# Double-buffering the query-rotation scratch in the second-layer attention head, with the pair-sum buffer reused for the cosine products

A Trainium2 kernel in raw Bass, reviewed for correctness before it was run.

## The reference

~~~python
import numpy as np
import jax
import jax.numpy as jnp
def _softmax(x, axis=-1):
    return jax.nn.softmax(x, axis=axis)
def _gelu(x):
    return jax.nn.gelu(x, approximate=True)
def _silu(x):
    return jax.nn.silu(x)
def _sigmoid(x):
    return jax.nn.sigmoid(x)
def _layernorm(x, axis=-1, eps=1e-05):
    m = jnp.mean(x, axis=axis, keepdims=True)
    v = jnp.var(x, axis=axis, keepdims=True)
    return (x - m) / jnp.sqrt(v + eps)
def _scatter_add(tgt, idx, src, axis=0):
    return tgt.at[idx].add(src)
def _segment_sum(src, seg, n):
    return jax.ops.segment_sum(src, seg, n)
kernel_name = 'mk_flamingo_gated_d2_seqx_r8_7550d1'
def setup_inputs(seed: int=0):
    np.random.seed(seed)
    _w = jnp.asarray
    def _rec_inputs():
        import jax
        import jax.numpy as jnp
        _rk = jax.random.key(seed)
        x = 7.22e-05 + 1 * jax.random.normal(jax.random.fold_in(_rk, 1), (32, 100, 256), jnp.float32)
        _lenS = 100 - jax.random.randint(jax.random.fold_in(_rk, 7), (32,), 0, max(1, 100 // 4) + 1, jnp.int32)
        _lenS2 = 1444 - jax.random.randint(jax.random.fold_in(_rk, 8), (32,), 0, max(1, 1444 // 4) + 1, jnp.int32)
        _ctx_512P = jax.random.normal(jax.random.fold_in(_rk, 11), (32, 16, 64), jnp.float32)
        _ctx_512c = jax.random.dirichlet(jax.random.fold_in(_rk, 511), 0.3 * jnp.ones((16,), jnp.float32), (32, 1444))
        _ctx_512t = jnp.einsum('bsk,bkd->bsd', _ctx_512c, _ctx_512P)
        _ctx_512t = _ctx_512t * jax.lax.rsqrt(jnp.mean(jnp.square(_ctx_512t)) + 1e-12) * 0.953939
        ctx_512 = -0.000514642 + 1.00011 * (_ctx_512t + 0.3 * jax.random.normal(jax.random.fold_in(_rk, 611), (32, 1444, 64), jnp.float32))
        _g = jax.random.normal(jax.random.fold_in(_rk, 9001), (2, 2), jnp.float32)
        _g = jnp.sign(_g) * jnp.maximum(jnp.abs(_g), 1.0) + (_g == 0) * 1.0
        g_xattn = _g[0]
        g_ffn = _g[1]
        return (x, ctx_512, g_xattn, g_ffn)
    x, ctx_512, g_xattn, g_ffn = _rec_inputs()
    def _L0_xattn_setup():
        import jax, jax.numpy as jnp
        import numpy as np
        B, S, H, NH, L = (2, 256, 256, 16, 64)
        HD = H // NH
        key = jax.random.key(seed)
        k1, k2, k3, k4, k5 = jax.random.split(key, 5)
        scale = 0.02
        return {'q': jax.random.normal(k1, (B, S, H), dtype=jnp.float32), 'latent_kv': jax.random.normal(k2, (B, S, L), dtype=jnp.float32), 'Wq': jax.random.normal(k3, (H, H), dtype=jnp.float32) * scale, 'Wkv_expand': jax.random.normal(k4, (2 * H, L), dtype=jnp.float32) * scale, 'Wout': jax.random.normal(k5, (H, H), dtype=jnp.float32) * scale}
    _L0_xattn_all = _L0_xattn_setup()
    _L0_xattn_in = {k: v for k, v in _L0_xattn_all.items() if k in ('Wq', 'Wkv_expand', 'Wout')}
    del _L0_xattn_all
    def _L0_ffn_setup():
        import jax, jax.numpy as jnp
        import numpy as np
        HIDDEN = 256
        INTER = 176
        N_EXPERTS = 8
        TOP_K = 2
        BSZ, SEQ = (1, 256)
        key = jax.random.key(seed)
        k1, k2, k3, k4, k5 = jax.random.split(key, 5)
        scale_h = 1.0 / np.sqrt(HIDDEN)
        scale_i = 1.0 / np.sqrt(INTER)
        return {'hidden_states': jax.random.normal(k1, (BSZ, SEQ, HIDDEN), dtype=jnp.float32), 'router_w': jax.random.uniform(k2, (N_EXPERTS, HIDDEN), jnp.float32, -scale_h, scale_h), 'w_gate': jax.random.uniform(k3, (N_EXPERTS, INTER, HIDDEN), jnp.float32, -scale_h, scale_h), 'w_up': jax.random.uniform(k4, (N_EXPERTS, INTER, HIDDEN), jnp.float32, -scale_h, scale_h), 'w_down': jax.random.uniform(k5, (N_EXPERTS, HIDDEN, INTER), jnp.float32, -scale_i, scale_i)}
    _L0_ffn_all = _L0_ffn_setup()
    _L0_ffn_in = {k: v for k, v in _L0_ffn_all.items() if k in ('router_w', 'w_gate', 'w_up', 'w_down')}
    del _L0_ffn_all
    def _L1_xattn_setup():
        import jax, jax.numpy as jnp
        import numpy as np
        B, S, L = (2, 128, 128)
        DIM_Q, H, K, D_C, D_CQ, R = (256, 16, 128, 64, 192, 64)
        def _rope_tables(length, dim):
            inv = 1.0 / 10000.0 ** (jnp.arange(0, dim, 2, dtype=jnp.float32) / dim)
            f = jnp.arange(length, dtype=jnp.float32)[:, None] * inv[None, :]
            sin = jnp.repeat(jnp.sin(f), 2, axis=-1)
            cos = jnp.repeat(jnp.cos(f), 2, axis=-1)
            return (sin, cos)
        def _rotate_half(x):
            half = x.shape[-1] // 2
            return jnp.concatenate([-x[..., half:], x[..., :half]], axis=-1)
        def _apply_rope(x, sin, cos):
            return x * cos + _rotate_half(x) * sin
        key = jax.random.key(seed)
        ks = jax.random.split(key, 8)
        return {'hidden_q': jax.random.normal(ks[0], (B, S, DIM_Q), jnp.float32), 'kv_c': jax.random.normal(ks[1], (B, L, D_C), jnp.float32), 'Wq': jax.random.normal(ks[2], (H * K, DIM_Q), jnp.float32) / np.sqrt(DIM_Q).astype(np.float32), 'w_kc_q': jax.random.normal(ks[3], (H, K, D_CQ), jnp.float32) / np.sqrt(K).astype(np.float32), 'w_kc_kv': jax.random.normal(ks[4], (H, K, D_C), jnp.float32) / np.sqrt(K).astype(np.float32), 'W_qr': jax.random.normal(ks[5], (H, D_CQ, R), jnp.float32) / np.float32(np.sqrt(D_CQ) * np.sqrt(R)), 'W_kr': jax.random.normal(ks[6], (H, D_C, R), jnp.float32) / np.sqrt(D_C).astype(np.float32), 'Wo': jax.random.normal(ks[7], (DIM_Q, H * K), jnp.float32) / np.sqrt(H * K).astype(np.float32)}
    _L1_xattn_all = _L1_xattn_setup()
    _L1_xattn_in = {k: v for k, v in _L1_xattn_all.items() if k in ('Wq', 'w_kc_q', 'w_kc_kv', 'W_qr', 'W_kr', 'Wo')}
    del _L1_xattn_all
    def _L1_ffn_setup():
        import jax, jax.numpy as jnp
        import numpy as np
        B, S, D, F = (4, 256, 256, 1024)
        EPS = 1e-05
        def activation_quant(x):
            scale = 127.0 / jnp.clip(jnp.max(jnp.abs(x), axis=-1, keepdims=True), EPS, None)
            return jnp.clip(jnp.round(x * scale), -128.0, 127.0) / scale
        def weight_quant(w):
            scale = 1.0 / jnp.clip(jnp.mean(jnp.abs(w)), EPS, None)
            return jnp.clip(jnp.round(w * scale), -1.0, 1.0) / scale
        def bitlinear(x, w, b):
            xq = activation_quant(x)
            wq = weight_quant(w)
            return jnp.einsum('bsd,fd->bsf', xq, wq) + b
        def layernorm(x, gamma, beta):
            mu = jnp.mean(x, axis=-1, keepdims=True)
            var = jnp.var(x, axis=-1, keepdims=True)
            return (x - mu) * jax.lax.rsqrt(var + EPS) * gamma + beta
        key = jax.random.key(seed)
        ks = jax.random.split(key, 7)
        return {'x': jax.random.normal(ks[0], (B, S, D), dtype=jnp.float32), 'w1': jax.random.normal(ks[1], (F, D), dtype=jnp.float32) * D ** (-0.5), 'b1': jax.random.normal(ks[2], (F,), dtype=jnp.float32) * 0.01, 'gamma': jnp.ones((F,), dtype=jnp.float32), 'beta': jnp.zeros((F,), dtype=jnp.float32), 'w2': jax.random.normal(ks[3], (D, F), dtype=jnp.float32) * F ** (-0.5), 'b2': jax.random.normal(ks[4], (D,), dtype=jnp.float32) * 0.01}
    _L1_ffn_all = _L1_ffn_setup()
    _L1_ffn_in = {k: v for k, v in _L1_ffn_all.items() if k in ('w1', 'b1', 'gamma', 'beta', 'w2', 'b2')}
    del _L1_ffn_all
    return {'x': x, 'ctx_512': ctx_512, 'g_xattn': g_xattn, 'g_ffn': g_ffn, 'L0_xattn_Wq': _L0_xattn_in['Wq'], 'L0_xattn_Wkv_expand': _L0_xattn_in['Wkv_expand'], 'L0_xattn_Wout': _L0_xattn_in['Wout'], 'L0_ffn_router_w': _L0_ffn_in['router_w'], 'L0_ffn_w_gate': _L0_ffn_in['w_gate'], 'L0_ffn_w_up': _L0_ffn_in['w_up'], 'L0_ffn_w_down': _L0_ffn_in['w_down'], 'L1_xattn_Wq': _L1_xattn_in['Wq'], 'L1_xattn_w_kc_q': _L1_xattn_in['w_kc_q'], 'L1_xattn_w_kc_kv': _L1_xattn_in['w_kc_kv'], 'L1_xattn_W_qr': _L1_xattn_in['W_qr'], 'L1_xattn_W_kr': _L1_xattn_in['W_kr'], 'L1_xattn_Wo': _L1_xattn_in['Wo'], 'L1_ffn_w1': _L1_ffn_in['w1'], 'L1_ffn_b1': _L1_ffn_in['b1'], 'L1_ffn_gamma': _L1_ffn_in['gamma'], 'L1_ffn_beta': _L1_ffn_in['beta'], 'L1_ffn_w2': _L1_ffn_in['w2'], 'L1_ffn_b2': _L1_ffn_in['b2']}
def reference(x, ctx_512, g_xattn, g_ffn, L0_xattn_Wq, L0_xattn_Wkv_expand, L0_xattn_Wout, L0_ffn_router_w, L0_ffn_w_gate, L0_ffn_w_up, L0_ffn_w_down, L1_xattn_Wq, L1_xattn_w_kc_q, L1_xattn_w_kc_kv, L1_xattn_W_qr, L1_xattn_W_kr, L1_xattn_Wo, L1_ffn_w1, L1_ffn_b1, L1_ffn_gamma, L1_ffn_beta, L1_ffn_w2, L1_ffn_b2):
    import jax
    import jax.numpy as jnp
    def _L0_xattn_ref(q, latent_kv, Wq, Wkv_expand, Wout):
        import jax, jax.numpy as jnp
        import numpy as np
        B, S, H, NH, L = (2, 256, 256, 16, 64)
        HD = H // NH
        b, sq, _ = q.shape
        sk = latent_kv.shape[1]
        qp = q @ Wq.T
        kv = latent_kv @ Wkv_expand.T
        k, v = jnp.split(kv, 2, axis=-1)
        qh = qp.reshape(b, sq, NH, HD).transpose(0, 2, 1, 3)
        kh = k.reshape(b, sk, NH, HD).transpose(0, 2, 1, 3)
        vh = v.reshape(b, sk, NH, HD).transpose(0, 2, 1, 3)
        inv_sqrt_d = 1.0 / jnp.sqrt(jnp.float32(HD))
        scores = jnp.einsum('bhqd,bhkd->bhqk', qh, kh) * inv_sqrt_d
        causal = jnp.tril(jnp.ones((sq, sk), dtype=bool))
        scores = jnp.where(causal, scores, jnp.finfo(scores.dtype).min)
        attn = jax.nn.softmax(scores, axis=-1)
        out = jnp.einsum('bhqk,bhkd->bhqd', attn, vh)
        out = out.transpose(0, 2, 1, 3).reshape(b, sq, H)
        return out @ Wout.T
    def _L0_ffn_ref(hidden_states, router_w, w_gate, w_up, w_down):
        import jax, jax.numpy as jnp
        import numpy as np
        HIDDEN = 256
        INTER = 176
        N_EXPERTS = 8
        TOP_K = 2
        BSZ, SEQ = (1, 256)
        B, S, H = hidden_states.shape
        x = hidden_states.reshape(-1, H)
        T = x.shape[0]
        logits = jnp.einsum('th,eh->te', x.astype(jnp.float32), router_w.astype(jnp.float32))
        probs = jax.nn.softmax(logits, axis=-1)
        scores, topk_idx = jax.lax.top_k(probs, TOP_K)
        topk_w = scores / (jnp.sum(scores, axis=-1, keepdims=True) + 1e-20)
        g = jnp.einsum('th,eih->tei', x, w_gate)
        u = jnp.einsum('th,eih->tei', x, w_up)
        act = jax.nn.silu(g) * u
        y = jnp.einsum('tei,ehi->teh', act, w_down)
        comb = jnp.zeros((T, N_EXPERTS), x.dtype).at[jnp.arange(T)[:, None], topk_idx].set(topk_w.astype(x.dtype))
        out = jnp.einsum('te,teh->th', comb, y)
        return out.reshape(B, S, H)
    def _L1_xattn_ref(hidden_q, kv_c, Wq, w_kc_q, w_kc_kv, W_qr, W_kr, Wo):
        import jax, jax.numpy as jnp
        import numpy as np
        B, S, L = (2, 128, 128)
        DIM_Q, H, K, D_C, D_CQ, R = (256, 16, 128, 64, 192, 64)
        def _rope_tables(length, dim):
            inv = 1.0 / 10000.0 ** (jnp.arange(0, dim, 2, dtype=jnp.float32) / dim)
            f = jnp.arange(length, dtype=jnp.float32)[:, None] * inv[None, :]
            sin = jnp.repeat(jnp.sin(f), 2, axis=-1)
            cos = jnp.repeat(jnp.cos(f), 2, axis=-1)
            return (sin, cos)
        def _rotate_half(x):
            half = x.shape[-1] // 2
            return jnp.concatenate([-x[..., half:], x[..., :half]], axis=-1)
        def _apply_rope(x, sin, cos):
            return x * cos + _rotate_half(x) * sin
        Bv, Sv, _ = hidden_q.shape
        _, Lv, _ = kv_c.shape
        q_hk = (hidden_q @ Wq.T).reshape(Bv, Sv, H, K)
        q_big = jnp.einsum('bshk,hkq->bshq', q_hk, w_kc_q)
        sin_q, cos_q = _rope_tables(Sv, D_CQ)
        q_big = _apply_rope(q_big, sin_q[None, :, None, :], cos_q[None, :, None, :])
        sin_k, cos_k = _rope_tables(Lv, D_C)
        kv_r = _apply_rope(kv_c, sin_k[None], cos_k[None])
        q_r = jnp.einsum('bshq,hqr->bhsr', q_big, W_qr)
        k_r = jnp.einsum('bld,hdr->bhlr', kv_r, W_kr)
        scores = jnp.einsum('bhsr,bhlr->bhsl', q_r, k_r)
        attn = jax.nn.softmax(scores, axis=-1)
        ctx_c = jnp.einsum('bhsl,bld->bhsd', attn, kv_r)
        ctx_lat = jnp.einsum('bhsd,hkd->bhsk', ctx_c, w_kc_kv)
        ctx = ctx_lat.transpose(0, 2, 1, 3).reshape(Bv, Sv, H * K)
        return ctx @ Wo.T
    def _L1_ffn_ref(x, w1, b1, gamma, beta, w2, b2):
        import jax, jax.numpy as jnp
        import numpy as np
        B, S, D, F = (4, 256, 256, 1024)
        EPS = 1e-05
        def activation_quant(x):
            scale = 127.0 / jnp.clip(jnp.max(jnp.abs(x), axis=-1, keepdims=True), EPS, None)
            return jnp.clip(jnp.round(x * scale), -128.0, 127.0) / scale
        def weight_quant(w):
            scale = 1.0 / jnp.clip(jnp.mean(jnp.abs(w)), EPS, None)
            return jnp.clip(jnp.round(w * scale), -1.0, 1.0) / scale
        def bitlinear(x, w, b):
            xq = activation_quant(x)
            wq = weight_quant(w)
            return jnp.einsum('bsd,fd->bsf', xq, wq) + b
        def layernorm(x, gamma, beta):
            mu = jnp.mean(x, axis=-1, keepdims=True)
            var = jnp.var(x, axis=-1, keepdims=True)
            return (x - mu) * jax.lax.rsqrt(var + EPS) * gamma + beta
        h = bitlinear(x, w1, b1)
        h = jax.nn.gelu(h, approximate=False)
        h = layernorm(h, gamma, beta)
        return bitlinear(h, w2, b2)
    x = x + jnp.tanh(g_xattn[0]) * _L0_xattn_ref(_layernorm(x, axis=-1), ctx_512, L0_xattn_Wq, L0_xattn_Wkv_expand, L0_xattn_Wout)
    x = x + jnp.tanh(g_ffn[0]) * _L0_ffn_ref(_layernorm(x, axis=-1), L0_ffn_router_w, L0_ffn_w_gate, L0_ffn_w_up, L0_ffn_w_down)
    x = x + jnp.tanh(g_xattn[1]) * _L1_xattn_ref(_layernorm(x, axis=-1), ctx_512, L1_xattn_Wq, L1_xattn_w_kc_q, L1_xattn_w_kc_kv, L1_xattn_W_qr, L1_xattn_W_kr, L1_xattn_Wo)
    x = x + jnp.tanh(g_ffn[1]) * _L1_ffn_ref(_layernorm(x, axis=-1), L1_ffn_w1, L1_ffn_b1, L1_ffn_gamma, L1_ffn_beta, L1_ffn_w2, L1_ffn_b2)
    return x
_drawn_inputs = setup_inputs
def setup_inputs(seed=0):
    import zlib
    import numpy as np
    out = dict(_drawn_inputs(seed))
    spreads = {'g_ffn': (-1.0, 0.2), 'L1_ffn_gamma': (1.0, 0.2), 'L1_ffn_beta': (0.0, 0.1)}
    factors = {'L0_xattn_Wq': 50.435, 'L1_ffn_b1': 4.82, 'L1_ffn_b2': 8.0}
    for name, (base, spread) in spreads.items():
        noise = np.random.default_rng([zlib.crc32(name.encode()), seed]).standard_normal(out[name].shape)
        drawn = base * np.exp(spread * noise) if base else spread * noise
        out[name] = jnp.asarray(drawn.astype(out[name].dtype))
    for name, factor in factors.items():
        out[name] = (out[name] * factor).astype(out[name].dtype)
    return out
~~~

## The kernel before

This version passed the check below.

Parts that the change does not touch are left out, as marked.

~~~python
from contextlib import ExitStack
import concourse.bass as bass
from concourse import mybir
F32 = mybir.dt.float32
F32R = mybir.dt.float32r
BF16 = mybir.dt.bfloat16
U32 = mybir.dt.uint32
ALU = mybir.AluOpType
ACT = mybir.ActivationFunctionType
AX = mybir.AxisListType
B, S, D = 32, 100, 256
LK, DL = 1444, 64
G = 4
NG = B // G
T = G * S
KT = D // 128
H = 16
HD = D // H
E, I = 8, 176
RAW = E * I * KT
IT = E * I // 128
HK, CQ, R = 128, 192, 64
HALF = CQ // 2
NT = 12
KP = 121
CH = 2
CQS = H * S // CH
QT = [128] * 6 + [32]
F = 1024
EPS = 1e-5
PRIMED = 1
ROUND = 12582912.0
def keys_of(r):
    return KP if r < 4 else KP - 1
def layernorm_stats(v, x, stats, mv, ve, n, done, at, carrier):
    for j in range(n):
# ... lines 37 to 41 left out
    v.wait_ge(done, PRIMED + at + 2 * n)
    v.tensor_scalar(ve[:, 0:n], mv[:, 0:n, 1], EPS, None, ALU.add).then_inc(done, 1)
def phase_load(nc, ctx, sem, io, m):
    loaded, gates = sem("inputs_loaded"), sem("gates_ready")
# ... lines 46 to 61 left out
def phase_l0_attention(nc, outer, sem, io, m):
    NQ = 4
    counters = []
    with ExitStack() as ctx:
        sb = lambda n, s, d=F32: ctx.enter_context(nc.sbuf_tensor(n, s, d))
        ps = lambda n, s, d=F32: ctx.enter_context(nc.psum_tensor(n, s, d))
# ... lines 68 to 108 left out
        NLOAD = 7
        NW = 11
        BESIDE_MM, BESIDE_OUT = ((0, 1, 2), (3,), (4,), (5, 6)), ((0, 1, 2), (3,), (), (4, 5, 6))
        ND = 9
        with nc.Block() as block:
            @block.sync
            def _(sp):
# ... lines 116 to 125 left out
                for c in range(4):
                    sp.dma_start(m.x[:, c * 8 * D:(c + 1) * 8 * D].rearrange("s (b d) -> s b d", b=8),
                                 io["x"][c * 8:(c + 1) * 8].rearrange("b s d -> s b d")).then_inc(x_rest if c else x_first, 16)
                for i, n in enumerate(("L0_gateT", "L0_upT", "L0_downT")):
                    w = io[n].rearrange("(k p) n -> p k n", p=128)
# ... lines 131 to 144 left out
            def _(v):
# ... lines 146 to 166 left out
                def evacuate(it, n):
                    v.wait_ge(dense_mm, PRIMED + it * ND + n + 1)
                    src = s_ps[:, n % 4, 0:T]
                    if n < 3:
                        hi, lo = (xt[0][:, n, :], xt[1][:, n, :]) if n < 2 else (latt[0][:], latt[1][:])
                        src = src if n < 2 else s_ps[0:DL, 2, 0:T]
                        v.tensor_copy(hi, src).then_inc(split_hi, 1)
                        v.wait_ge(split_hi, PRIMED + it * 3 + n + 1)
# ... lines 175 to 177 left out
                    elif n < 7:
                        v.tensor_copy(kt[:, n - 5, :], src).then_inc(dense_out, 1)
                    else:
                        for j in range(2):
                            ins = v.tensor_copy(va[:, 2 * (n - 7) + j, :, 0:HD],
# ... lines 183 to 192 left out
                def group(it, more):
# ... lines 194 to 212 left out
                    def add_x(b):
                        v.wait_ge(f_ready, PRIMED + it * G + b + 1)
                        v.scalar_tensor_tensor(xg(b), f_ps[0:S, 0:D], m.tg[0:S, 0:1], xg(b), ALU.mult, ALU.add).then_inc(x_added, 1)
                    block_keys(it, 1)
                    for q in range(NQ):
# ... lines 218 to 289 left out
            def _(pe):
                pe.wait_ge(w_ready, PRIMED + NW)
                parts = ((0, 0), (0, 1), (1, 0))
                def dense(it, n):
                    if n < 4:
                        pe.wait_ge(diff_ready, PRIMED + it * G * NQ)
                    else:
                        pe.wait_ge(dense_out, PRIMED + it * ND + n - 3)
                    o = s_ps[:, n % 4, 0:T]
# ... lines 299 to 313 left out
                    elif n < 7:
                        pe.wait_ge(dense_out, PRIMED + it * ND + 3)
                        for i, (w, x) in enumerate(parts):
                            mm = pe.matmul(o, wk[w][:, (n - 5) * 128:(n - 4) * 128], latt[x][:], start=(i == 0), stop=(i == 2))
                    else:
                        for j in range(2):
                            cols = slice((2 * (n - 7) + j) * S, (2 * (n - 7) + j + 1) * S)
# ... lines 321 to 324 left out
                def group(it, more):
                    def scores(b, q):
                        n = it * G * NQ + b * NQ + q
                        pe.wait_ge(kbd_ready, PRIMED + it * G + b + 1)
                        pe.wait_ge(diff_ready, PRIMED + n - NQ + 1 if b > 0 else it * G * NQ)
                        o = s_ps[0:S, q, 0:4 * S]
                        pe.matmul(o, identb[0:S, 0:S], mask[:].rearrange("p h k -> p (h k)"), start=True, stop=False)
# ... lines 332 to 391 left out
def phase_moe(nc, outer, sem, io, m):
    counters = []
    with ExitStack() as ctx:
        sb = lambda n, s, d=F32: ctx.enter_context(nc.sbuf_tensor(n, s, d))
        ps = lambda n, s, d=F32: ctx.enter_context(nc.psum_tensor(n, s, d))
# ... lines 397 to 399 left out
        RING = 4
# ... lines 401 to 433 left out
        NW = 4
        NR = 11 + 4 * G
        LN_AT = 4
        with nc.Block() as block:
# ... lines 438 to 467 left out
            def _(v):
# ... lines 469 to 482 left out
                def group(it, more):
# ... lines 484 to 507 left out
                    v.wait_ge(rexp_ready, PRIMED + it + 1)
                    step(v.tensor_reduce(rsum[:], rexp[:], AX.X, ALU.add))
                    settle()
                    step(v.reciprocal(rinv[:], rsum[:]))
# ... lines 512 to 521 left out
                    gate(0)
                    step(v.tensor_tensor(wsum[:], top[:, :, 0], top[:, :, 1], ALU.add))
                    settle()
                    step(v.tensor_copy(topf[:], topi[:, :, 0:2]))
                    step(v.tensor_scalar(wsum[:], wsum[:], 1e-20, None, ALU.add))
                    settle()
                    step(v.reciprocal(winv[:], wsum[:]))
# ... lines 529 to 534 left out
                    settle()
                    step(v.tensor_tensor(comb[:], comb1[:], comb2[:], ALU.add))
                    assert n[0] == NR
                    gate(1)
# ... lines 539 to 557 left out
                    for h in range(2):
                        xs = m.x[:, bass.ds((it * G + 2 * h) * D, 2 * D)]
                        v.scalar_tensor_tensor(xs, y_ps[0:S, h, :], m.tg[0:S, 2:3], xs, ALU.mult, ALU.add).then_inc(x_added, 1)
                    v.wait_ge(x_added, PRIMED + (it + 1) * 2)
                normalise_rows(0)
# ... lines 563 to 674 left out
def phase_l1_weights(nc, outer, sem, io, m):
    with ExitStack() as ctx:
        sb = lambda n, s, d=F32: ctx.enter_context(nc.sbuf_tensor(n, s, d))
        ps = lambda n, s, d=F32: ctx.enter_context(nc.psum_tensor(n, s, d))
# ... lines 679 to 686 left out
        with nc.Block() as block:
# ... lines 688 to 697 left out
            def _(pe):
# ... lines 699 to 706 left out
                for h in range(H):
                    if h >= 2:
                        pe.wait_ge(m_out, h - 1)
                    for i in range(2):
                        mm = pe.matmul(b_ps[0:HALF, h % 2, i * DL:(i + 1) * DL], qr[:, h, i * HALF:(i + 1) * HALF], kr[:, h, :], start=True, stop=True)
                    mm.then_inc(m_mm, 1)
                for hh in range(H // 2):
                    if hh >= 2:
                        pe.wait_ge(c_out, hh - 1)
                    for c in range(2):
                        h = 2 * (4 * c + hh % 4) + hh // 4
                        mm = pe.matmul(b_ps[c * DL:(c + 1) * DL, 2 + hh % 2, 0:D], kckv[:, h, :], wo[:, h, :], start=True, stop=True)
                    mm.then_inc(c_mm, 1)
            @block.vector
            def _(v):
                for h in range(H):
                    v.wait_ge(a_mm, h + 1)
                    src = a_ps[:, h % 4, 0:KT * CQ].rearrange("p (k q) -> p k q", k=KT)
                    v.tensor_copy(m.a[0][:, :, h, :], src).then_inc(a_hi, 1)
                    v.wait_ge(a_hi, h + 1)
                    v.tensor_tensor(m.a[1][:, :, h, :], src, m.a[0][:, :, h, :].bitcast(F32), ALU.subtract).then_inc(a_out, 1)
            @block.scalar
            def _(a):
                for h in range(H):
                    a.wait_ge(m_mm, h + 1)
                    src = b_ps[0:HALF, h % 2, 0:2 * DL].rearrange("p (i d) -> p i d", i=2)
                    a.activation(m.mqk[:, :, h, :], src, ACT.Copy).then_inc(m_out, 1)
                for hh in range(H // 2):
                    a.wait_ge(c_mm, hh + 1)
                    a.activation(m.cvo[:, hh, :], b_ps[:, 2 + hh % 2, 0:D], ACT.Copy).then_inc(c_out, 1)
def phase_l1_attention(nc, outer, sem, io, m):
    NQT = len(QT)
    NU = G * CH * NT
    NP, CP, BP = NU // 2, NT // 2, CH * NT // 2
    ACC = CP - 1
    CT = CH * NT
    HEADS = [2 * i for i in range(H // 2)] + [2 * i + 1 for i in range(H // 2)]
    HALFQ, QUART = CQS // 2, CQS // 4
    with ExitStack() as ctx:
        counters = []
        sb = lambda n, s, d=F32: ctx.enter_context(nc.sbuf_tensor(n, s, d))
        ps = lambda n, s, d=F32: ctx.enter_context(nc.psum_tensor(n, s, d))
        def count(name):
            counters.append(sem(name))
            return counters[-1]
        qcos, qsin = sb("c_qcos", [HALF, 2, S]), sb("c_qsin", [HALF, 2, S])
        kcos, ksin = sb("c_kcos", [KP, NT, DL]), sb("c_ksin", [KP, NT, DL])
        stats, mv, ve, rstd = sb("c_stats", [S, G, 6]), sb("c_mv", [S, G, 2]), sb("c_ve", [S, G]), sb("c_rstd", [S, G])
        xa, xr = sb("c_xa", [S, G, D]), sb("c_xr", [S, G, D])
        xt = [sb(f"c_xt{i}", [128, KT, T], F32R) for i in range(2)]
        rc, rs, rot = sb("c_rc", [HALF, 2, T]), sb("c_rs", [HALF, 2, T]), sb("c_rot", [HALF, 4, 2, T])
        q1 = sb("c_q1", [128, G, CH * CQS], F32R)
        q2 = sb("c_q2", [65, G, CH * CQS], F32R)
        kv, kva = sb("c_kv", [KP, NT, DL]), sb("c_kva", [KP, NT, DL])
        val, ones = sb("c_val", [KP, 2, NT, DL]), sb("c_ones", [KP, 32])
        k1 = [sb(f"c_k1{i}", [128, NT * KP], F32R) for i in range(2)]
        k2 = [sb(f"c_k2{i}", [65, NT * KP], F32R) for i in range(2)]
        mneg = sb("c_mneg", [128, 2, NQT], F32R)
        p, psum, acc = sb("c_p", [KP, 4, CQS]), sb("c_psum", [KP, 2, CQS]), sb("c_acc", [KP, CQS])
        onum, oden, rdb, ct = sb("c_onum", [128, HALFQ]), sb("c_oden", [128, QUART]), sb("c_rdb", [128, HALFQ]), sb("c_ct", [128, 2, HALFQ])
        den, rden = sb("c_den", [S, CQS // S]), sb("c_rden", [S, CQS // S])
        s_ps = ps("c_s_ps", [128, 4, 512])
        o_ps = ps("c_o_ps", [128, 512])
        m_ps = ps("c_m_ps", [128, 3, 512])
        wide_banks = lambda i: s_ps[:, 2 * (i % 2):2 * (i % 2) + 2, :]
        t_loaded, consts = sem("c_t_loaded"), count("c_consts")
        xa_loaded, xr_loaded, x_stored = sem("c_xa_loaded"), [sem(f"c_xr_loaded{j}") for j in range(G)], sem("c_x_stored")
        ln, rstd_ready, xn_ready = count("c_ln"), count("c_rstd_ready"), count("c_xn_ready")
        xt_ps_ready, split_hi, xt_ready = count("c_xt_ps_ready"), count("c_split_hi"), count("c_xt_ready")
        wide_ready, roped, rot_ready = count("c_wide_ready"), count("c_roped"), count("c_rot_ready")
        q_ps_ready, q1_ready, q2_ready = count("c_q_ps_ready"), count("c_q1_ready"), count("c_q2_ready")
        kv_loaded, kv_roped, kva_ready = sem("c_kv_loaded"), count("c_kv_roped"), count("c_kva_ready")
        v_ready = count("c_v_ready")
        kt_ready, k1_hi, k1_ready, k2_ready = count("c_kt_ready"), count("c_k1_hi"), count("c_k1_ready"), count("c_k2_ready")
        maxs_ready, mneg_ready, row_loaded = count("c_maxs_ready"), count("c_mneg_ready"), [sem(f"c_row_loaded{i}") for i in range(CH)]
        s_ready, exp_ready = count("c_s_ready"), count("c_exp_ready")
        psum_ready, acc_ready, den_done, od_ready = count("c_psum_ready"), count("c_acc_ready"), count("c_den_done"), count("c_od_ready")
        pv_done, on_ready, rden_ready, ct_ready = count("c_pv_done"), count("c_on_ready"), count("c_rden_ready"), count("c_ct_ready")
        den_loaded, rdb_row, rdb_loaded = sem("c_den_loaded"), sem("c_rdb_row"), sem("c_rdb_loaded")
        f_ready, x_added = count("c_f_ready"), count("c_x_added")
        parts = ((0, 0), (0, 1), (1, 0))
        HEAD_DEN, HEAD_KEYS, HEAD_PROJECT, HEAD_MAX = 1, 2, 6, (4, 7, 8, 10, 11, 12, 13)
        MAX_FIRST = len([i for i in HEAD_MAX if i < HEAD_PROJECT])
        def beside_head(i):
            if i == HEAD_DEN:
                return ("den", -1)
            if i == HEAD_KEYS:
                return ("keys", 0)
            if i == HEAD_PROJECT:
                return ("project", -1)
            if i in HEAD_MAX:
                return ("max", 0, 0, HEAD_MAX.index(i))
            return ("none",)
        FIRST, LATER, NEXT = (1, 2, 3, 4, 6, 7, 8), (0, 1, 3, 4, 6, 7, 8), (12, 13, 15, 16, 18, 19, 20)
        def beside(j, slot):
            later = LATER if j > 0 else FIRST
            if slot in later:
                return ("max", j, 1, later.index(slot))
# ... lines 805 to 821 left out
        with nc.Block() as block:
            @block.sync
            def _(sp):
# ... lines 825 to 886 left out
                load_rows(0)
                sp.dma_start(qcos[:], io["qcos"]).then_inc(t_loaded, 16)
                sp.dma_start(qsin[:], io["qsin"]).then_inc(t_loaded, 16)
                sp.dma_start(kcos[:], io["kcos"]).then_inc(t_loaded, 16)
                sp.dma_start(ksin[:], io["ksin"]).then_inc(t_loaded, 16)
# ... lines 892 to 909 left out
                for j in range(G):
                    sp.wait_ge(xr_loaded[j], 16 * NG)
                sp.sem_inc(m.carrier, 1)
                sp.wait_ge(x_stored, 16 * B)
                sp.sem_inc(m.carrier, 1)
            @block.gpsimd
            def _(g):
                def deviation(n):
                    g.wait_ge(ln, PRIMED + (n + 1) * (2 * G + 1))
                    g.tensor_tensor(rstd[:], ve[:], m.mhalf[0:S, 0:G], ALU.pow).then_inc(rstd_ready, 1)
                def rotate_keys(b, a):
                    if a == 0:
                        if not isinstance(b, int):
                            g.wait_ge(kt_ready, PRIMED + b * 3)
                        g.wait_ge(kv_loaded, (b + 1) * 48)
                        g.wait_ge(v_ready, PRIMED + b)
                        g.tensor_tensor(kva[:], kv[:], kcos[:], ALU.mult).then_inc(kv_roped, 1)
                    if a == 1:
                        g.wait_ge(kv_roped, PRIMED + 2 * b + 1)
                        g.tensor_tensor(kv[:], kv[:], ksin[:], ALU.mult).then_inc(kv_roped, 1)
                    if a == 2:
                        g.wait_ge(kv_roped, PRIMED + 2 * b + 2)
                        for i in range(2):
                            c0 = slice(i * DL // 2, (i + 1) * DL // 2)
                            c1 = slice((1 - i) * DL // 2, (2 - i) * DL // 2)
                            g.tensor_tensor(kva[:, :, c0], kva[:, :, c0], kv[:, :, c1], ALU.add).then_inc(kva_ready, 1)
                def place_values(b, i):
                    g.wait_ge(kva_ready, PRIMED + 2 * b + 2)
                    g.sem_inc(m.carrier, 1)
                    g.tensor_copy(val[:, i, :, :], kva[:]).then_inc(v_ready, 1)
                def copy_keys(b, j):
                    g.wait_ge(k1_hi, PRIMED + (b + 1) * 3)
                    g.sem_inc(m.carrier, 1)
                    g.tensor_copy(k2[j % 2][0:DL, :], k1[j % 2][0:DL, :]).then_inc(k2_ready, 1)
                def head(gi):
                    for i in range(H):
                        n = gi * H + i
                        if i >= 4:
                            g.wait_ge(q_ps_ready, PRIMED + gi * (H // 2) + i // 2 - 1)
                        g.wait_ge(roped, PRIMED + 2 * (n + 1))
                        for a in range(2):
                            g.tensor_tensor(rot[:, i % 4, a, :], rc[:, a, :], rs[:, 1 - a, :], ALU.add).then_inc(rot_ready, 1)
                        if i == 5:
                            copy_keys(gi * G, 0)
                def add_pair(it, u, j, c, q):
                    k = keys_of(2 * q)
                    g.wait_ge(exp_ready, PRIMED + 4 * (it * NP + u + 1))
                    g.wait_ge(acc_ready, PRIMED + ACC * ((it * G + j) * CH + c) + max(q - 2, 1) * (q > 1))
                    g.sem_inc(m.carrier, 1)
                    g.tensor_tensor(psum[0:k, u % 2, :], p[0:k, 2 * u % 4, :], p[0:k, (2 * u + 1) % 4, :], ALU.add).then_inc(psum_ready, 1)
                def group(it, more):
                    for u, j, c, q in pairs():
                        b, at = it * G + j, c * CP + q
                        add_pair(it, u, j, c, q)
                        if more or j + 1 < G:
                            if at < 3:
                                rotate_keys(b + 1, at)
                            if at == 4:
                                g.wait_ge(pv_done, PRIMED + b * CT)
                                place_values(b + 1, (j + 1) % 2)
                        if at == 5 and j + 1 < G:
                            copy_keys(b + 1, j + 1)
                        if at == 5 and j + 1 == G and more:
                            deviation(it + 1)
                deviation(0)
                g.wait_ge(t_loaded, 16 * 4)
                for i in range(3):
                    rotate_keys(0, i)
                place_values(0, 0)
                head(0)
                with g.Fori(0, NG - 1) as it:
                    group(it, True)
                    head(it + 1)
                group(NG - 1, False)
            @block.vector
            def _(v):
                def row_stats(n):
                    v.wait_ge(xa_loaded, 16 * (n + 1))
                    layernorm_stats(v, lambda j: xa[:, j, :], stats, mv, ve, G, ln, n * (2 * G + 1), m.carrier)
                def normalise_rows(n):
                    v.wait_ge(rstd_ready, PRIMED + n + 1)
                    for j in range(G):
                        v.tensor_scalar(xa[:, j, :], xa[:, j, :], mv[:, j, 0:1], rstd[:, j:j + 1],
# ... lines 993 to 1000 left out
                    for k in range(3):
                        cols = slice(k * 4 * KP, (k + 1) * 4 * KP)
                        v.wait_ge(k1_hi, PRIMED + b * 3 + k + 1)
                        v.tensor_tensor(k1[j % 2][DL:128, cols], m_ps[0:DL, k, 0:4 * KP], k1[j % 2][0:DL, cols].bitcast(F32),
                                        ALU.subtract).then_inc(k1_ready, 1)
                def reduce_max(ch, c, t):
                    n = QT[t]
                    v.wait_ge(maxs_ready, PRIMED + ch * NQT + t + 1)
                    v.tensor_reduce(mneg[0:n, c, t:t + 1], m_ps[0:n, :, 0:4 * KP], AX.XY, ALU.max, negate=True).then_inc(mneg_ready, 1)
                def invert(ch):
                    v.wait_ge(den_loaded, 64 * (ch + 1))
                    v.reciprocal(rden[:], den[:]).then_inc(rden_ready, 1)
                def normalise(ch, c):
                    v.wait_ge(rdb_loaded, 32 * (ch + 1))
                    v.tensor_tensor(ct[:, c, :], onum[:], rdb[:], ALU.mult).then_inc(ct_ready, 1)
                def add_x(b, j, n):
                    v.wait_ge(f_ready, PRIMED + b + 1)
                    v.wait_ge(xr_loaded[j], 16 * (n + 1))
                    v.scalar_tensor_tensor(xr[:, j, :], m_ps[0:S, 2, 0:D], m.tg[0:S, 1:2], xr[:, j, :], ALU.mult, ALU.add).then_inc(x_added, 1)
                def add_sums(ch, q, n):
                    k = keys_of(2 * q)
                    v.wait_ge(psum_ready, PRIMED + n + 1)
                    if q == 1:
                        v.wait_ge(den_done, PRIMED + ch)
                        v.tensor_tensor(acc[0:k, :], psum[0:k, 0, :], psum[0:k, 1, :], ALU.add).then_inc(acc_ready, 1)
                    if q > 1:
                        v.wait_ge(acc_ready, PRIMED + ACC * ch + q - 1)
                        v.tensor_tensor(acc[0:k, :], acc[0:k, :], psum[0:k, q % 2, :], ALU.add).then_inc(acc_ready, 1)
                def head(gi, prev):
                    def low_queries(pair):
                        v.wait_ge(q1_ready, PRIMED + 4 * (gi * (H // 2) + pair + 1))
                        v.sem_inc(m.carrier, 1)
                        for half in range(2):
                            rows = slice(half * DL, (half + 1) * DL)
                            v.tensor_tensor(q2[0:DL, :, head_cols(2 * pair + half)], o_ps[rows, 0:T].rearrange("p (b s) -> p b s", b=G),
                                            q1[rows, :, head_cols(2 * pair + half)].bitcast(F32), ALU.subtract).then_inc(q2_ready, 1)
                    if prev:
                        add_sums(gi * G * CH - 1, CP - 1, gi * NP - 1)
                    for i in range(H):
                        n = gi * H + i
                        v.wait_ge(wide_ready, PRIMED + n + 1)
                        v.wait_ge(rot_ready, PRIMED + 2 * n)
                        for dst, tab in ((rc, qcos), (rs, qsin)):
                            v.tensor_tensor(dst[:].rearrange("p a (b s) -> p a b s", b=G),
                                            wide_banks(i)[0:HALF, :, 0:T].rearrange("p a (b s) -> p a b s", b=G),
                                            tab[:].unsqueeze(2).broadcast_to((HALF, 2, G, S)), ALU.mult).then_inc(roped, 1)
                        if i >= 3 and i % 2 == 1:
                            low_queries(i // 2 - 1)
                        if prev and i == 3:
                            invert(gi * G * CH - 1)
                        if prev and i == 5:
                            normalise(gi * G * CH - 1, 1)
                        what, *at = beside_head(i)
                        if what == "keys":
                            split_keys(gi * G, 0)
                        if what == "project" and prev:
                            add_x(gi * G - 1, G - 1, gi - 1)
                        if what == "max":
                            reduce_max(gi * G * CH, 0, at[2])
                    low_queries(H // 2 - 1)
                def group(it, more):
                    for u, j, c, q in pairs():
                        ch = (it * G + j) * CH + c
                        if (j, c) != (0, 0) and q == 4:
                            normalise(ch - 1, 1 - c)
                        for half in range(2):
                            what, *at = beside(j, (u % BP) * 2 + half)
                            if what == "keys":
                                split_keys(it * G + at[0], at[0])
                            if what == "max":
                                reduce_max((it * G + at[0]) * CH + at[1], at[1], at[2])
                            if what == "project":
                                add_x(it * G + at[0], at[0], it)
                            if what == "rows" and j == G - 1 and more:
                                split_rows(it + 1)
                            if half == 0 and u > 0:
                                add_sums(ch if q > 0 else ch - 1, (q - 1) % CP, it * NP + u - 1)
                        if (j, c) != (0, 0) and q == 2:
                            invert(ch - 1)
                        if more and (j, c, q) == (G - 1, 0, 4):
                            row_stats(it + 1)
                        if more and (j, c, q) == (G - 1, 1, 0):
                            normalise_rows(it + 1)
                row_stats(0)
                for i in range(2):
# ... lines 1086 to 1102 left out
            def _(a):
# ... lines 1104 to 1133 left out
                def group(it):
                    for u, j, c, q in pairs():
                        ch, k = (it * G + j) * CH + c, keys_of(2 * q)
                        for w in range(2 * u, 2 * u + 2):
                            n = it * NU + w
                            for i in range(2):
                                a.wait_ge(s_ready, PRIMED + 2 * n + i + 1)
                                if w >= 4:
                                    a.wait_ge(pv_done, PRIMED + n - 3)
                                    a.wait_ge(psum_ready, PRIMED + it * NP + u - 1)
                                else:
                                    a.wait_ge(pv_done, PRIMED + it * NU)
                                    a.wait_ge(psum_ready, PRIMED + it * NP)
# ... lines 1147 to 1163 left out
            def _(pe):
# ... lines 1165 to 1194 left out
                def head(gi, prev):
                    def wide(i):
                        if i >= 2:
                            pe.wait_ge(roped, PRIMED + 2 * (gi * H + i - 1))
                        for a in range(2):
                            for q, (w, x) in enumerate(parts):
                                for k in range(KT):
                                    mm = pe.matmul(wide_banks(i)[0:HALF, a, 0:T], m.a[w][:, k, HEADS[i], a * HALF:(a + 1) * HALF], xt[x][:, k, :],
                                                   start=(q == 0 and k == 0), stop=(q == 2 and k == KT - 1))
                        mm.then_inc(wide_ready, 1)
                    def absorbed(pair):
                        n = gi * (H // 2) + pair
                        pe.wait_ge(rot_ready, PRIMED + 4 * (n + 1))
                        if pair >= 1:
                            pe.wait_ge(q1_ready, PRIMED + 4 * n)
# ... lines 1210 to 1212 left out
                        for a in range(2):
                            for half in range(2):
                                i = 2 * pair + half
                                mm = pe.matmul(o_ps[half * DL:(half + 1) * DL, 0:T], m.mqk[:, a, HEADS[i], :], rot[:, i % 4, a, :], start=(a == 0), stop=(a == 1))
                        mm.then_inc(q_ps_ready, 1)
                    pe.wait_ge(xt_ready, PRIMED + (gi + 1) * KT)
# ... lines 1219 to 1242 left out
                def group(it, more):
# ... lines 1244 to 1274 left out
                    def job(j, slot):
                        b = it * G + j
                        what, *at = beside(j, slot)
                        if what == "den" and at[0] >= 0:
                            if slot == 2:
                                pe.wait_ge(mneg_ready, PRIMED + (b * CH + 1) * NQT + LATER.index(1) + 1)
                            elif j + 1 < G:
                                pe.wait_ge(mneg_ready, PRIMED + (b + 1) * CH * NQT + NEXT.index(13) + 1)
                            else:
                                pe.wait_ge(x_added, PRIMED + b)
                            sums(it * G * CH + at[0])
# ... lines 1286 to 1288 left out
                        if what == "project":
                            if j + 1 < G:
                                pe.wait_ge(k1_ready, PRIMED + (b + 2) * 3)
                            else:
                                pe.wait_ge(mneg_ready, PRIMED + (b * CH + 2) * NQT)
                            project(it * G + at[0])
# ... lines 1295 to 1328 left out
def phase_l1_ffn(nc, outer, sem, io, m):
    FT = F // 128
    P = 128
    NTL = B * S // P
    CK = 5
    NCK = NTL // CK
    RING = 8
    LAST = 8
    with ExitStack() as ctx:
        counters = []
        sb = lambda n, s, d=F32: ctx.enter_context(nc.sbuf_tensor(n, s, d))
        ps = lambda n, s, d=F32: ctx.enter_context(nc.psum_tensor(n, s, d))
# ... lines 1341 to 1381 left out
        NX = CK + 1 + 3 + CK + 1
        def tile_at(i, lag):
            return i - lag if 0 <= i - lag < NTL else None
        with nc.Block() as block:
            @block.sync
# ... lines 1387 to 1409 left out
            def _(g):
# ... lines 1411 to 1416 left out
                for i in range(NTL + 4):
# ... lines 1418 to 1421 left out
                    if t is not None:
                        g.wait_ge(norm_ready, PRIMED + t + 1)
                        g.tensor_tensor(h1[:, t % RING, :], hg[:, t % RING, :], gamma[:], ALU.mult).then_inc(gamma_ready, 1)
                        g.wait_ge(gamma_ready, PRIMED + t + 1)
                        g.tensor_tensor(h1[:, t % RING, :], h1[:, t % RING, :], beta[:], ALU.add).then_inc(beta_ready, 1)
                    t = tile_at(i, 1)
                    if t is not None:
# ... lines 1429 to 1431 left out
                    if t is not None:
                        g.wait_ge(b2_ready, PRIMED + 1)
                        g.wait_ge(x_loaded[t // CK], 16)
                        if t >= RING:
                            g.wait_ge(x_added, PRIMED + t - RING + 1)
                        g.tensor_tensor(res[:, t % RING, :], rows[:, t, :], b2[:], ALU.add).then_inc(res_ready, 1)
            @block.vector
            def _(v):
# ... lines 1440 to 1444 left out
                def rows_ahead(c):
# ... lines 1446 to 1468 left out
                    for j in range(CK):
                        step(v.tensor_scalar(xn[:, j, :], xn[:, j, :], xscale[:, c * CK + j:c * CK + j + 1], ROUND, ALU.mult, ALU.add))
                    yield
                    settle()
                    step(v.tensor_scalar(xq[:], xn[:], -ROUND, None, ALU.add))
                    assert n[0] == (c + 1) * NX, n
                    yield
# ... lines 1476 to 1479 left out
                def quantize(raw, w, i):
                    yield v.tensor_scalar(raw[:], raw[:], wscale[:, i:i + 1], ROUND, ALU.mult, ALU.add)
                    yield v.tensor_scalar(raw[:], raw[:], -ROUND, 1.0, ALU.add, ALU.min)
                    yield v.tensor_scalar(w[:], raw[:], -1.0, None, ALU.max)
                def step(i, ahead, second):
# ... lines 1485 to 1489 left out
                    if t is not None:
                        v.wait_ge(rounded, PRIMED + t + 1)
                        if t >= 2:
                            v.wait_ge(ht_ps_ready, PRIMED + t - 1)
                        v.tensor_scalar(hq[:, t % 2, :], hg[:, t % RING, :], -ROUND, None, ALU.add).then_inc(hq_ready, 1)
                    t = tile_at(i, 0)
                    if t is not None:
                        v.wait_ge(h_ready, PRIMED + t + 1)
                        if t >= RING:
                            v.wait_ge(rounded, PRIMED + t - RING + 1)
                        v.scalar_tensor_tensor(h1[:, t % RING, :], h_ps[:, t % 2, :], xdeq[:, t:t + 1], b1[:], ALU.mult, ALU.add).then_inc(h1_ready, 1)
                    t = tile_at(i, 2)
                    if t is not None:
# ... lines 1503 to 1515 left out
                    if t is not None:
                        v.wait_ge(ssq_ready, PRIMED + t + 1)
                        v.tensor_scalar(hve[:, t:t + 1], hssq[:, t:t + 1], 1.0 / F, EPS, ALU.mult, ALU.add).then_inc(ve_ready, 1)
                    t = tile_at(i, LAST)
                    if t is not None:
                        v.wait_ge(y_ready, PRIMED + t + 1)
                        v.wait_ge(res_ready, PRIMED + t + 1)
                        v.wait_ge(deq_ready, PRIMED + t + 1)
                        v.scalar_tensor_tensor(rows[:, t, :], y_ps[:, t % 2, 0:D], hdeq[:, t:t + 1], res[:, t % RING, :], ALU.mult, ALU.add).then_inc(x_added, 1)
                    if ahead:
                        next(ahead)
# ... lines 1527 to 1540 left out
                v.wait_ge(w_loaded, 16 * 2)
                pre(v.tensor_reduce(wabs[:, 0:1], w1r[:], AX.XY, ALU.add, apply_absolute_value=True))
                pre(v.tensor_reduce(wabs[:, 1:2], w2r[:], AX.XY, ALU.add, apply_absolute_value=True))
                v.wait_ge(w_sum, PRIMED + 1)
                pre(v.tensor_scalar(wmean[:], h_ps[:, 0, 0:2], 1.0 / (F * D), EPS, ALU.mult, ALU.max))
# ... lines 1546 to 1556 left out
                for i in range(NTL + LAST):
                    c = i // CK + 1
                    if i % CK == 0:
                        ahead = rows_ahead(c) if c < NCK else None
                    step(i, ahead, second)
                v.wait_ge(x_added, PRIMED + NTL)
# ... lines 1563 to 1636 left out
def build(nc, io):
    with ExitStack() as outer:
        sb = lambda n, s, d=F32: outer.enter_context(nc.sbuf_tensor(n, s, d))
        sem = lambda n: outer.enter_context(nc.semaphore(n))
# ... lines 1641 to 1645 left out
        io["spill"] = nc.dram_tensor("x_spill", (B, S, D), F32, kind="Internal").ap()
        io["den"] = nc.dram_tensor("l1_denominators", (CQS,), F32, kind="Internal").ap()
        with ExitStack() as l1:
            sl = lambda n, s, d=F32: l1.enter_context(nc.sbuf_tensor(n, s, d))
            m.a = [sl(f"l1_a{i}", [128, KT, H, CQ], F32R) for i in range(2)]
            m.mqk = sl("l1_mqk", [HALF, 2, H, DL])
            m.cvo = sl("l1_cvo", [128, H // 2, D])
            with nc.sbuf_tensor("x_rows", [S, B * D], F32) as m.x, nc.sbuf_tensor("raw_weights", [128, 3 * RAW], F32) as early:
# ... lines 1654 to 1671 left out
def constants():
# ... lines 1673 to 1684 left out
    sin, cos = rope_tables(S, CQ)
    c["qcos"] = np.ascontiguousarray(np.stack([cos[:, :HALF].T, cos[:, HALF:].T], 1))
    c["qsin"] = np.ascontiguousarray(np.stack([sin[:, HALF:].T, -sin[:, :HALF].T], 1))
    sin, cos = rope_tables(LK, DL)
    p, r = np.arange(KP)[:, None], np.arange(NT)[None, :]
# ... lines 1690 to 1695 left out
def kernel(**inputs):
# ... lines 1697 to 1719 left out
    for n, v in lay.items():
        arrays[f"in_{n}"] = v
        io[n] = nc.dram_tensor(f"in_{n}", v.shape, F32, kind="ExternalInput").ap()
    io["out"] = nc.dram_tensor("out_rows", (B, S, D), F32, kind="ExternalOutput").ap()
# ... lines 1724 to 1727 left out
~~~

## The change

The head computes each query head's rotary products on the Vector engine and adds them on GpSimd. With one `rc`/`rs` pair, the Vector engine had to wait for the previous trip's additions before it could write. The change gives both products two slots indexed by `i % 2`: the sine products get a wider `rs`, and the cosine products borrow the two slots of `psum`. The wait on `rot_ready` is relaxed by one trip, so the multiplications of one head overlap the additions of the head before, and no extra SBUF is used.

~~~diff
--- before.py
+++ after.py
@@ -753,9 +753,9 @@
         kcos, ksin = sb("c_kcos", [KP, NT, DL]), sb("c_ksin", [KP, NT, DL])
         stats, mv, ve, rstd = sb("c_stats", [S, G, 6]), sb("c_mv", [S, G, 2]), sb("c_ve", [S, G]), sb("c_rstd", [S, G])
         xa, xr = sb("c_xa", [S, G, D]), sb("c_xr", [S, G, D])
         xt = [sb(f"c_xt{i}", [128, KT, T], F32R) for i in range(2)]
-        rc, rs, rot = sb("c_rc", [HALF, 2, T]), sb("c_rs", [HALF, 2, T]), sb("c_rot", [HALF, 4, 2, T])
+        rs, rot = sb("c_rs", [HALF, 2, 2 * T]), sb("c_rot", [HALF, 4, 2, T])
         q1 = sb("c_q1", [128, G, CH * CQS], F32R)
         q2 = sb("c_q2", [65, G, CH * CQS], F32R)
         kv, kva = sb("c_kv", [KP, NT, DL]), sb("c_kva", [KP, NT, DL])
         val, ones = sb("c_val", [KP, 2, NT, DL]), sb("c_ones", [KP, 32])
@@ -947,9 +947,9 @@
                         if i >= 4:
                             g.wait_ge(q_ps_ready, PRIMED + gi * (H // 2) + i // 2 - 1)
                         g.wait_ge(roped, PRIMED + 2 * (n + 1))
                         for a in range(2):
-                            g.tensor_tensor(rot[:, i % 4, a, :], rc[:, a, :], rs[:, 1 - a, :], ALU.add).then_inc(rot_ready, 1)
+                            g.tensor_tensor(rot[:, i % 4, a, :], psum[0:HALF, i % 2, a * T:(a + 1) * T], rs[:, i % 2, (1 - a) * T:(2 - a) * T], ALU.add).then_inc(rot_ready, 1)
                         if i == 5:
                             copy_keys(gi * G, 0)
                 def add_pair(it, u, j, c, q):
                     k = keys_of(2 * q)
@@ -1038,11 +1038,11 @@
                         add_sums(gi * G * CH - 1, CP - 1, gi * NP - 1)
                     for i in range(H):
                         n = gi * H + i
                         v.wait_ge(wide_ready, PRIMED + n + 1)
-                        v.wait_ge(rot_ready, PRIMED + 2 * n)
-                        for dst, tab in ((rc, qcos), (rs, qsin)):
-                            v.tensor_tensor(dst[:].rearrange("p a (b s) -> p a b s", b=G),
+                        v.wait_ge(rot_ready, PRIMED + (2 * (n - 1) if i >= 2 else 2 * gi * H))
+                        for dst, tab in ((psum[0:HALF, i % 2, :], qcos), (rs[:, i % 2, :], qsin)):
+                            v.tensor_tensor(dst.rearrange("p (a b s) -> p a b s", a=2, b=G),
                                             wide_banks(i)[0:HALF, :, 0:T].rearrange("p a (b s) -> p a b s", b=G),
                                             tab[:].unsqueeze(2).broadcast_to((HALF, 2, G, S)), ALU.mult).then_inc(roped, 1)
                         if i >= 3 and i % 2 == 1:
                             low_queries(i // 2 - 1)
~~~

## The check

The check is the build for the chip, then a run in the instruction-level simulator with its race detector on. The run must end, and the outputs must be finite and agree with the reference within bounds. The ways it can end:

A. it passes
B. a data race: two accesses to the same memory (SBUF, PSUM or DRAM) that nothing orders, a PSUM bank conflict among them
C. a semaphore race: a wait that different increments can meet, or an increment or clear that is not ordered with a wait and can change what the wait sees
D. deadlock or hang: instructions wait on each other for ever, whether the build finds the cycle, the simulator stops, or the run times out
E. NaN or inf turns up in an output or on the way
F. wrong values: finite, but they differ from the reference by more than the check allows
G. a read of memory that was never written or still holds another tile's data, or an access out of bounds
H. the build refuses the kernel: no space, an operand or instruction that the hardware rules do not allow, or a check of the builder such as low-precision accumulation
I. the chip stops the program with an error

## The review, before the run

**Space and shapes.** T = 400, CQS = 800, HALF = 96 and KP = 121. The old `rc` and `rs` took 3200 bytes each per partition. The new `rs` takes 2·800·4 = 6400, so the total is unchanged. A `psum` slot holds 800 floats = 2·T, which is what `"p (a b s) -> p a b s"` with a=2, b=4 needs. `psum` is an SBUF tensor, so GpSimd may read it. The visible uses of `rc` are all replaced.

**Values.** The sum was `rc[:, a] + rs[:, 1-a]`. It is now columns `a*T:(a+1)*T` of `psum` plus `(1-a)*T:(2-a)*T` of `rs`. These are the same elements. Each trip writes all 96 rows and 800 columns before GpSimd reads them, so nothing is read unwritten.

**Reuse inside a head.** Trip n writes slot `i % 2`, last read by GpSimd in trip n-2. Two increments per trip make that read complete at `PRIMED + 2*(n-1)`, which is the new wait. The reader waits for `roped` at `PRIMED + 2*(n+1)`, so both products have landed. The same chain orders trip n's write after the write of trip n-2.

**Across heads.** Trips 0 and 1 wait for `PRIMED + 2*gi*H`, meaning every addition of the earlier heads. For `gi = 0` it is already met.

**Previous group into head.** GpSimd's last pair sums are u = 46 (slot 0) and u = 47 (slot 1). The head opens with `add_sums(gi * G * CH - 1, CP - 1, gi * NP - 1)`, which waits for `psum_ready` at `PRIMED + gi*NP`. All GpSimd writes are therefore complete before the Vector engine overwrites either slot. The Vector read of slot 0 (q = 4) is also complete, because the q = 5 addition waits for `acc_ready` of the one before.

**Slot 1 at trip 1.** This place deserves the least trust. The q = 5 `add_sums` reads `psum[0:120, 1, :]` on the Vector engine. Trip 1 then writes `psum[0:96, 1, :]` on the same engine.

No visible semaphore proves that the read completed. `wide_ready` comes from PE, whose visible code shows no dependence on that sum before `wide(1)`. `rot_ready` covers only earlier heads. The order is program order, with trip 0's two multiplications in between.

This is write-after-read. The Trainium skill's page "VectorE: DVE Perf Modes" says the next operation does not start until the pipe drains, except that one that is not held starts earlier. The same-engine hazard it measures is read-after-write. That makes the order sound on the engine. However, GpSimd's `rotate_keys` does guard such cases: the `kv_roped` wait at `a == 1` and the `v_ready` wait protect only its own earlier reads. A strict race detector would object here.

**Head into group.** `add_pair` at u = 0 and 1 overwrites slots that GpSimd read in trips 14 and 15. It waits for `exp_ready`. That follows the scores, which come after the head in PE order. The head's last `absorbed` pair waits for `rot_ready` at `PRIMED + 4*(n+1)`, covering all 32 additions. The Vector writes were already observed through `roped`.

**Other users of `psum`.** The Vector engine folds pairs q = 0..5 into `acc`, five additions in all, matching `ACC = CP - 1`. The denominators can therefore come from `acc`, and no visible PE or ScalarE code reads `psum`. ScalarE waits on `psum_ready`, whose count is unchanged.

**Ordering lost by the weaker wait.** PE guards `s_ps` with `roped`, GpSimd guards the `rot` ring with `q_ps_ready`, and `low_queries` waits for `q1_ready`. None of them leaned on the Vector engine's older `rot_ready` value.

**Deadlock and semaphores.** Every changed wait is equal or lower, no increments moved, and all engines run in order, so no new cycle appears. Apart from the initial `PRIMED`, GpSimd alone increments `rot_ready`. Register expressions of this form are already used elsewhere.

Chances: A 0.64, B 0.27, C 0.01, D 0.02, E 0.01, F 0.02, G 0.01, H 0.02, I 0.00.

Forecast: A

## The result

The version failed with a data race.

~~~text
RaceCondition: Single-core race (core 0)
WRITE(c_psum) without proper synchronization with prior op READ(c_psum) which is DVE instruction #1455, but this WRITE is only synchronized with DVE instructions through #1454.
Prior Instruction I-6326 : DVE TensorTensor wait:S[c_acc_ready]>=R[DVE_tmp_6323] out=[dt.float32@c_acc_set:[[800, 120], [1, 800]]] in=[dt.float32@c_acc_set:[[800, 120], [1, 800]], dt.float32@c_psum_set+800:[[1600, 120], [1, 800]]] op=AluOpType.add  update:S[c_acc_ready]++1
Current Instruction I-6341 : DVE TensorTensor wait:S[c_rot_ready]>=R[DVE_tmp_6332] out=[dt.float32@c_psum_set+800:[[1600, 96], [1, 800]]] in=[dt.float32@c_s_ps_set+1024:[[2048, 96], [512, 2], [1, 400]], dt.float32@c_qcos_set:[[200, 96], [100, 2], [0, 4], [1, 100]]] op=AluOpType.mult  update:S[c_roped]++1
~~~

## The repair

A later version passed the same check. Against the failing version:

~~~diff
--- before.py
+++ after.py
@@ -1034,18 +1034,20 @@
                             rows = slice(half * DL, (half + 1) * DL)
                             v.tensor_tensor(q2[0:DL, :, head_cols(2 * pair + half)], o_ps[rows, 0:T].rearrange("p (b s) -> p b s", b=G),
                                             q1[rows, :, head_cols(2 * pair + half)].bitcast(F32), ALU.subtract).then_inc(q2_ready, 1)
                     if prev:
                         add_sums(gi * G * CH - 1, CP - 1, gi * NP - 1)
                     for i in range(H):
                         n = gi * H + i
                         v.wait_ge(wide_ready, PRIMED + n + 1)
                         v.wait_ge(rot_ready, PRIMED + (2 * (n - 1) if i >= 2 else 2 * gi * H))
+                        if i < 2 and prev:
+                            v.wait_ge(acc_ready, PRIMED + ACC * gi * G * CH)
                         for dst, tab in ((psum[0:HALF, i % 2, :], qcos), (rs[:, i % 2, :], qsin)):
                             v.tensor_tensor(dst.rearrange("p (a b s) -> p a b s", a=2, b=G),
                                             wide_banks(i)[0:HALF, :, 0:T].rearrange("p a (b s) -> p a b s", b=G),
                                             tab[:].unsqueeze(2).broadcast_to((HALF, 2, G, S)), ALU.mult).then_inc(roped, 1)
                         if i >= 3 and i % 2 == 1:
                             low_queries(i // 2 - 1)
                         if prev and i == 3:
                             invert(gi * G * CH - 1)
                         if prev and i == 5:
~~~

## Why

**The fault.** The change made the Vector engine a writer of `psum`. Before it, GpSimd wrote `psum` in `add_pair` and the Vector engine only read it in `add_sums`. `add_pair` respects those reads through its wait on `acc_ready`. The new writer has no such wait:

`v.wait_ge(rot_ready, PRIMED + (2 * (n - 1) if i >= 2 else 2 * gi * H))`

**Matching the message.**
- The prior instruction updates `c_acc_ready` and reads `c_psum_set+800` on 120 rows. Offset 800 is slot 1, so `q % 2` is 1. With 120 rows, `keys_of(2 * q)` leaves q = 3 or 5. The q = 3 read, and the q = 5 reads of earlier chunks, are covered by the `acc_ready` waits of later sums, so this is the q = 5 sum of a group's last chunk. That is the sum that opens the head: `add_sums(gi * G * CH - 1, CP - 1, gi * NP - 1)`.
- The current instruction writes `c_psum_set+800` from `c_s_ps_set+1024` and `c_qcos`. Offset 1024 is two banks of 512, which `wide_banks(i)` gives for odd i.
- For i = 3 and above, PE's `wide` waits for `roped` from two trips earlier, and the Vector engine learns of that through `wide_ready`. So the trip is i = 1, the first odd one, for which `wide` has no `roped` wait.

**Why the two are unordered.** `ACC` is 5, and 8 chunks per group give 40 sums per group. The q = 5 sum waits for `acc_ready` at `PRIMED + 40*gi - 1` and raises it to `PRIMED + 40*gi`. Nothing visible makes the Vector engine wait for that last increment before trip 1. Trip 1 waits for `rot_ready` at `2*gi*H`, which only covers earlier heads. The tool states the gap as one instruction: the read is #1455, and the write is synchronized through #1454. That fits the sum's own wait, which stops one increment short.

Trip 0 is clean. It overwrites slot 0, whose last Vector reader is the q = 4 sum, and the q = 5 sum has already waited for that one.

**Both halves of the change matter.** At trip 1 the old wait asked for `2*(gi*H + 1)`. That means GpSimd had finished trip 0's additions, which wait for trip 0's `roped` increments. Those come from Vector instructions after the q = 5 sum. Since the detector speaks of instructions "through" a number, the old wait would probably have ordered the slot-1 write too (not run). Borrowing `psum` brought in a new earlier reader, and relaxing the wait dropped the indirect path behind it.

**The repair.** The two added lines are the whole repair:

`if i < 2 and prev:`
`v.wait_ge(acc_ready, PRIMED + ACC * gi * G * CH)`

The threshold is `PRIMED + 40*gi`, exactly the increment of the q = 5 sum. The read is then complete before either slot is written. This orders the access itself and is not a way round the checker. `prev` leaves out the first head, which has no earlier sums.

The reported race concerns slot 1 alone. A wait for i = 1 only should therefore be enough (not run). Made already at trip 0, the wait holds the first product until the last sum completes, which slot 0 does not need.

**Not settled.** The lines between group and head are partly left out, so it is not shown that #1454 is the q = 4 sum. The cost of the added wait is not shown either.

## On a chip

Harm on a chip looks unlikely but is not shown either way. Both accesses are on the in-order Vector engine with trip 0's two products between them; the Trainium skill's page "VectorE: DVE Perf Modes" measures a same-engine hazard for read-after-write, and reports that one intervening Vector instruction removed even that. It gives no measurement of write-after-read and warns that the drain is not a data-visibility fence.

## The review in hindsight

The review found the cause and chose another letter. Under "Slot 1 at trip 1" it named the q = 5 read and the trip 1 write, saw that "No visible semaphore proves that the read completed", and even wrote "A strict race detector would object here." It still forecast A, with B at 0.27.

The step that went wrong is "That makes the order sound on the engine." It answers a question about silicon, whereas the check includes a race detector. A forecast of A needs program order on one engine to satisfy the detector, and the review gave no ground for that. The passing version spoke against this: `rotate_keys` waits on `kv_roped` before overwriting `kv`, which its own preceding multiplication read. The review cited that guard and then gave it too little weight.

A second gap is in "None of them leaned on the Vector engine's older `rot_ready` value." The paragraph checked `s_ps`, the `rot` ring and `low_queries`, but not the new `psum` write. Following the old threshold `2*n` at trip 1 back through GpSimd to trip 0's `roped` suggests that it would have carried the missing order (not run).

The accounts of slot 0, of the GpSimd writes and of the element mapping agree with the message and the repair.

## What to carry to other kernels

When a buffer gets a second use, list the last readers of its first use, those on the new writer's own engine included, and find for each slot the wait that proves the read finished. Here this race detector refused a same-engine write-after-read without a semaphore wait, so program order is no answer to it. When a wait is relaxed in the same change, recount what the old threshold implied indirectly, above all on the first trips, where steady-state ring waits do not yet apply.
